# A change to a kernel

A Trainium2 kernel in raw Bass. Each change is traced through the code before it is run; then its result is given, and at the end why.

## The inputs

From the reference program:

~~~python
kernel_name = 'mk_prb_d1_jaxref_r8_4b669b'
~~~

The reference program's inputs, by name, type and shape:

~~~text
L0_attn_x: float32 [16, 512, 128]
L0_attn_W_qkv: float32 [128, 3072]
L0_attn_b_qkv: float32 [3072]
L0_attn_W_out: float32 [1024, 128]
L0_attn_b_out: float32 [128]
L0_ffn_wqkv: float32 [2, 128, 1536]
L0_ffn_q_scale: float32 [2, 64]
L0_ffn_k_scale: float32 [2, 64]
L0_ffn_wo: float32 [2, 512, 128]
L0_ffn_ln_g: float32 [2, 128]
L0_ffn_ln_b: float32 [2, 128]
L0_ffn_w1: float32 [2, 128, 682]
L0_ffn_b1: float32 [2, 682]
L0_ffn_w2: float32 [2, 341, 128]
L0_ffn_b2: float32 [2, 128]
~~~

## The kernel

This version passes the check below. Parts that the changes do not touch are left out, as marked.

~~~python
import itertools
import numpy as np
from contextlib import ExitStack
import concourse.bass as bass
from concourse import mybir
F32 = mybir.dt.float32
F32R = mybir.dt.float32r
BF16 = mybir.dt.bfloat16
ALU = mybir.AluOpType
ACT = mybir.ActivationFunctionType
AX = mybir.AxisListType
BATCH, SEQ, DIM = 16, 512, 128
P = 128
TILES = SEQ // P
HEAD = 64
HEADS = 16
PAIRS = HEADS * HEAD // P
WINDOW = 64
DEPTH = 2
LHEADS = 8
LPAIRS = LHEADS * HEAD // P
INNER = LHEADS * HEAD
HID = int(DIM * 4 * 2 / 3)
HID_CHUNKS = [(c, min(P, HID - c)) for c in range(0, HID, P)]
BAND = P + WINDOW
BLOCK = WINDOW
BLOCKS = SEQ // BLOCK
QK_SCALE = 8.0
EPS = 1e-5
MASK_ROW = 16000.0
MASK_CAUSAL = -5.0
MASK_BAND = -float(2.0 ** 110)
CAUSAL_AT = [0, 512, 1024, 896]
CAUSAL_USES = [(0, 512, [(0, 0)]), (512, 512, [(1, 0), (3, 384)]), (1024, 256, [(2, 0)])]
MAX_USES = [[(0, 0), (1, P)], [(2, 0)], [(3, 0)]]
A_ROUND = [("a_proj", 1), ("a_st", 0), ("a_ot", -1), ("a_max", 1), ("a_out", -1), ("a_pv", 0, 0),
           ("a_neg", 1), ("a_pv", 0, 1)]
F_ROUND = [("f_st", 0), ("f_max", 1), ("f_ot", -1), ("f_pv", 0, 0), ("f_neg", 1), ("f_pv", 0, 1)]
F_FRONT = [("f_q", 0), ("f_k", 0), ("f_v", 0), ("f_q", 1), ("f_qt", 0), ("f_k", 1), ("f_kt", 0), ("f_v", 1),
           ("f_q", 2), ("f_qt", 1), ("f_k", 2), ("f_kt", 1), ("f_v", 2), ("f_q", 3), ("f_qt", 2), ("f_k", 3), ("f_kt", 2),
           ("f_v", 3), ("f_qt", 3), ("f_kt", 3)]
RING = 8
def both(us):
    return [("pe", u, (), (2 * k, 2 * k + 1), ()) for k, u in enumerate(us)]
STEPS = {
    "norm": [("sp", 4.0, (), (), ()), ("dve", 2.0, (0,), (), ()), ("pool", 1.0, (1,), (), ()), ("dve", 1.4, (2,), (), ())],
    "xt": [("pe", 0.52, (), (0,), ()), ("act", 0.65, (0,), (), ()), ("dve", 0.75, (1,), (), (0,))],
    "a_proj": [("pe", 0.8, (), (0,), ()), ("pe", 0.74, (), (1,), ()), ("act", 0.72, (0,), (), (0,)), ("act", 0.72, (1,), (), (1,))],
    "a_v": [("pe", 0.86, (), (0,), ()), ("act", 0.62, (0,), (), (0,))],
    "a_max": both([0.22, 0.18, 0.24]) + [("dve", us, (b // 2,), (), (b,)) for b, us in enumerate((0.74, 0.74, 0.52, 0.52, 0.62, 0.62))],
    "a_neg": [("pe", 0.23, (), (0,), ()), ("act", 0.62, (0,), (), (0,))],
    "a_st": both([1.28, 1.28, 0.64]) + [("act", us, (b // 2,), (), (b,)) for b, us in enumerate((0.72, 0.6, 0.6, 0.6, 0.4, 0.4))],
    "a_pv": [("pe", 1.22, (), (0,), ()), ("dve", 0.65, (0,), (), (0,))],
    "a_ot": [("pe", 0.46, (), (0,), ()), ("act", 0.74, (0,), (), (0,))],
    "a_out": [("pe", 0.89, (), (0,), ()), ("dve", 0.74, (0,), (), (0,))],
    "f_first": [("pe", 0.52, (), (0,), ()), ("act", 1.25, (0,), (), (0,))],
    "f_q": [("pe", 0.89, (), (0,), ()), ("act", 0.62, (0,), (), ()), ("dve", 1.55, (1,), (), (0,)), ("dve", 0.7, (), (), ()),
            ("dve", 0.7, (), (), ()), ("pool", 2.45, (3,), (), ()), ("pool", 1.05, (4,), (), ())],
    "f_k": [("pe", 0.89, (), (0,), ()), ("act", 0.62, (0,), (), ()), ("dve", 1.55, (1,), (), (0,)), ("dve", 0.7, (), (), ()),
            ("pool", 2.3, (3,), (), ()), ("pool", 1.25, (2,), (), ()), ("pool", 1.05, (5,), (), ())],
    "f_v": [("pe", 0.87, (), (0,), ()), ("act", 1.8, (0,), (), (0,))],
    "f_qt": [("pe", 0.45, (), (0,), ()), ("act", 0.62, (0,), (), (0,))],
    "f_kt": [("pe", 0.45, (), (0,), ()), ("act", 0.62, (0,), (), (0,))],
    "f_max": both([0.2, 0.18]) + [("dve", 0.67, (b // 2,), (), (b,)) for b in range(4)],
    "f_neg": [("pe", 0.25, (), (0,), ()), ("act", 0.62, (0,), (), (0,))],
    "f_st": both([1.5]) + [("act", 0.62, (0,), (), (b,)) for b in range(2)],
    "f_pv": [("pe", 0.64, (), (0,), ()), ("dve", 0.65, (0,), (), (0,))],
    "f_ot": [("pe", 0.46, (), (0,), ()), ("act", 0.62, (0,), (), (0,))],
    "f_wo": [("pe", 3.45, (), (0,), ()), ("dve", 1.45, (0,), (), (0,))],
    "f_mean": [("pe", 0.87, (), (0,), ()), ("act", 1.25, (0,), (), (0,))],
    "f_var": [("pe", 0.9, (), (0,), ()), ("dve", 0.15, (0,), (), (0,)), ("pool", 0.95, (1,), (), ())],
    "f_rep": [("pe", 1.0, (), (0,), ()), ("dve", 0.8, (0,), (), (0,)), ("act", 0.75, (1,), (), ())],
    "f_gate": [("pe", 0.9, (), (k,), ()) for k in range(3)] + [("act", us, (k,), (), (k,)) for k, us in enumerate((2.0, 0.7, 0.6))],
    "f_up": [("pe", 0.9, (), (0,), ()), ("dve", 0.78, (0,), (), (0,))],
    "f_down": [("pe", 2.6, (), (0,), ()), ("dve", 1.55, (0,), (), (0,))],
    "out": [("pe", 1.82, (), (0,), ()), ("dve", 0.75, (0,), (), (0,))]}
TILING = {"a_max": "rows", "a_st": "rows", "f_max": "rows", "f_st": "rows", "a_pv": "columns", "f_pv": "columns"}
CHANGE = 0.09
HOP = {"pe": 0.15, "act": 0.1, "dve": 0.15, "pool": 0.2, "sp": 0.1}
def rounds(steps, pairs, layer=()):
    return [(step[0], *layer, r + step[1], *step[2:]) for r in range(-1, pairs + 1) for step in steps
            if 0 <= r + step[1] < pairs]
def attention_round(r):
    out = []
    for step in A_ROUND:
        task = (step[0], r + step[1], *step[2:])
        if 0 <= task[1] < PAIRS:
            out.append(task)
            if task[0] == "a_proj" and task[1] % 2 == 0:
                out.append(("a_v", task[1] // 2, 0))
            elif task[0] == "a_max" and task[1] % 2 == 0:
                out.append(("a_v", task[1] // 2, 1))
    return out
def layer_tasks(l):
    start = [("norm",), ("f_first",)] if l == 0 else []
    tail = [(kind, l) for kind in ("f_wo", "f_mean", "f_var", "f_rep", "f_gate")] + [("f_up", l, j) for j in range(len(HID_CHUNKS))]
    return start + [(kind, l, t) for kind, t in F_FRONT] + rounds(F_ROUND, LPAIRS, (l,)) + tail + [("f_down", l)] + \
        ([("out",)] if l == DEPTH - 1 else [])
ATTENTION = [("xt",)] + [task for r in range(-1, PAIRS + 1) for task in attention_round(r)]
A_FRONT = ("xt", "a_proj", "a_v", "a_max", "a_neg")
STREAMS = [layer_tasks(0), layer_tasks(1), [task for task in ATTENTION if task[0] in A_FRONT],
           [task for task in ATTENTION if task[0] not in A_FRONT]]
LAST_UP = len(HID_CHUNKS) - 1
def pair_before(i, kind, p, *rest):
    return [(i, (kind, p, *rest), 0) if p >= 0 else (i - 1, (kind, p + PAIRS, *rest), 0)]
# ... lines 106 to 123 left out
        first = [(i, ("f_first",) if at[0] == 0 else ("f_down", 0), 99)]
# ... lines 125 to 146 left out
def holds(kind, k):
    return {("f_q", 1): [("f_k", 3)], ("f_k", 1): [("f_q", 3)], ("f_q", 2): [("f_k", 5)], ("f_k", 2): [("f_q", 4)],
            ("f_q", 4): [("f_k", 6)], ("f_k", 5): [("f_q", 6)], ("f_q", 6): [("f_qt", 0)], ("f_k", 6): [("f_kt", 0)],
            ("a_st", 3): [("a_pv", 0)], ("f_st", 1): [("f_pv", 0)], ("a_ot", 1): [("a_out", 0)]}.get((kind, k), [])
LAST_OF = {kind: len(steps) - 1 for kind, steps in STEPS.items()}
CLAIMS = {kind: 1 + max((b for *_, claims, _ in steps for b in claims), default=-1) for kind, steps in STEPS.items()}
ON_PE = {kind: sum(us for engine, us, *_ in steps if engine == "pe") for kind, steps in STEPS.items()}
class Course:
    def __init__(self, idle, tiling, engines, slots, used, done, latest, at, before):
        self.tiling = tiling
        self.idle, self.engines, self.slots, self.used = idle, engines, slots, used
        self.done, self.latest, self.at, self.before = done, latest, at, before
# ... lines 159 to 167 left out
        for k, (engine, us, after, claims, freed) in enumerate(STEPS[task[0]]):
# ... lines 169 to 184 left out
    def after(self, i, task, at, idle, engines, ends, read):
        slots = list(self.slots)
        for slot, t in read:
            slots[slot] = t
        done = {**self.done, (i, task): ends}
        done.pop((i - 3, task), None)
        return Course(idle, TILING.get(task[0]) if ON_PE[task[0]] else self.tiling, engines, slots, self.used + CLAIMS[task[0]], done, {**self.latest, task[0]: ends}, at,
                      (self.before, (i, task)))
def least_idle(width, offsets, spread, weight):
    share = []
    for part in STREAMS:
# ... lines 196 to 226 left out
ORDER = least_idle(40, (0.0, 1.4, 1.1, 1.2), 0.2, 0.05)
PLACE = {event: k for k, event in enumerate(ORDER)}
assert len(PLACE) == len(ORDER) == BATCH * sum(len(part) for part in STREAMS)
def earlier(i, task, which):
    for k in range(PLACE[i, task] - 1, -1, -1):
        if which(ORDER[k][1]):
            return ORDER[k]
    return None, None
def before_it(i, task, other):
    return earlier(i, task, lambda t: t == other)[0]
def numbered(marks):
    return [(event, m) for event in ORDER for m in marks.get(event[1][0], ())]
class Signal:
    def __init__(self, sem, marks):
        self.sem = sem
        self.at = {name: k + 1 for k, name in enumerate(numbered(marks))}
    def now(self, i, task, mark):
        return self.at[(i, task), mark]
    def wait(self, engine, i, task, mark):
        if i is not None:
            engine.wait_ge(self.sem, self.now(i, task, mark))
class Ring:
    def __init__(self, banks, filled, read, marks):
        self.banks, self.filled, self.read = banks, filled, read
        n = len(banks)
        self.use = {name: (k % n, k // n + 1) for k, name in enumerate(numbered(marks))}
    def slot(self, i, task, mark):
        return self.use[(i, task), mark][0]
    def bank(self, i, task, mark):
        return self.banks[self.slot(i, task, mark)]
    def wait_filled(self, engine, i, task, mark):
        if i is not None:
            slot, n = self.use[(i, task), mark]
            engine.wait_ge(self.filled[slot], n)
    def wait_read(self, engine, i, task, mark):
        if i is not None:
            slot, n = self.use[(i, task), mark]
            engine.wait_ge(self.read[slot], n)
    def latest(self, i, task, uses):
        last = {}
        for other, mark in uses:
            j = before_it(i, task, other)
            slot, n = self.use[(j, other), mark]
            last[slot] = max(last.get(slot, 0), n)
        return last
    def wait_all_read(self, engine, i, task, uses):
        for slot, n in self.latest(i, task, uses).items():
            engine.wait_ge(self.read[slot], n)
    def claim(self, engine, i, task, mark, after=()):
        return self.claims(engine, i, task, [mark], after)[0]
    def claims(self, engine, i, task, marks, after=()):
        last = self.latest(i, task, after)
        for mark in marks:
            slot, n = self.use[(i, task), mark]
            last[slot] = max(last.get(slot, 0), n - 1)
        for slot, n in last.items():
            if n > 0:
                engine.wait_ge(self.read[slot], n)
        return [self.bank(i, task, mark) for mark in marks]
    def raise_filled(self, ins, i, task, mark):
        ins.then_inc(self.filled[self.slot(i, task, mark)], 1)
    def raise_read(self, ins, i, task, mark):
        ins.then_inc(self.read[self.slot(i, task, mark)], 1)
# ... lines 290 to 304 left out
def prenorm_attention_and_local_transformer(nc, x, W_qkv, b_qkv, W_out, b_out, wqkv, q_scale, k_scale,
                                            wo, ln_g, ln_b, w1, b1, w2, b2, rope, out):
    ctx = ExitStack()
    with ctx:
        def sb(name, shape, dt=F32):
            return ctx.enter_context(nc.sbuf_tensor(name, shape, dt))
        def sem(name):
            return ctx.enter_context(nc.semaphore(name))
        Wqkv = [sb(f"Wqkv_{s}", [P, 3 * HEADS * HEAD], F32R) for s in ("hi", "lo")]
        Wout = sb("Wout", [P, PAIRS, DIM])
        Lqkv = [sb(f"Lqkv{l}", [P, 3 * INNER]) for l in range(DEPTH)]
        Lwo = [sb(f"Lwo{l}", [P, LPAIRS, DIM]) for l in range(DEPTH)]
        Lw1 = [sb(f"Lw1{l}", [P, 2 * HID]) for l in range(DEPTH)]
        Lw2 = [sb(f"Lw2{l}", [P, len(HID_CHUNKS), DIM]) for l in range(DEPTH)]
        bqkv = sb("bqkv", [P, 3 * PAIRS])
        bout = sb("bout", [P, 1])
        lng, lnb = sb("lng", [P, DEPTH]), sb("lnb", [P, DEPTH])
        b1s = sb("b1s", [P, DEPTH, 2, len(HID_CHUNKS)])
        b2s = sb("b2s", [P, DEPTH])
        rope_t = sb("rope_t", [P, DEPTH, 4, TILES, HEAD])
        ident = sb("ident", [P, P])
        identb = sb("identb", [P, P], BF16)
        mask_row = sb("mask_row", [P, P], BF16)
        future_k = sb("future_k", [P, P], BF16)
        band = sb("band", [P, 2, BAND], BF16)
        row_of = sb("row_of", [P, 2, P], BF16)
        future = sb("future", [P, SEQ], BF16)
        later_k = sb("later_k", [P, P], BF16)
        ahead = sb("ahead", [P, SEQ], BF16)
        no_key = sb("no_key", [P, BLOCK], BF16)
        masked_last = sb("masked_last", [P, P], BF16)
        minus_first = sb("minus_first", [P, P], BF16)
        masked_first = sb("masked_first", [P, P], BF16)
        minus_half = sb("minus_half", [P, LHEADS])
        center = sb("center", [P, P])
        mean_of = sb("mean_of", [P, 2])
        x_res = sb("x_res", [P, TILES, DIM])
        x_rows = sb("x_rows", [P, TILES, DIM])
        xT = [sb(f"xT_{s}", [P, SEQ], F32R) for s in ("hi", "lo")]
        lT = sb("lT", [P, SEQ])
# ... lines 345 to 355 left out
        neg = [sb(f"neg{b}", [P, TILES, P], BF16) for b in range(2)]
        negT = [sb(f"negT{b}", [P, SEQ], BF16) for b in range(2)]
        probs = [sb(f"probs{b}", [P, 1280]) for b in range(2)]
        Oa = sb("Oa", [P, TILES, P])
        OaT = sb("OaT", [P, SEQ])
        rec_a = sb("rec_a", [P, TILES])
        aT = sb("aT", [P, SEQ])[:, :]
        aT_sum = sb("aT_sum", [P, SEQ])[:, :]
        Qf = [sb(f"Qf{l}", [P, LPAIRS, SEQ]) for l in range(DEPTH)]
        K_padded = [sb(f"Kf{l}", [P, BLOCK + LPAIRS * SEQ]) for l in range(DEPTH)]
        Kf = [part[:, BLOCK:].rearrange("p (c n) -> p c n", c=LPAIRS) for part in K_padded]
        Vf = [sb(f"Vf{l}", [P, TILES, LHEADS, HEAD + 1]) for l in range(DEPTH)]
        V_shifted = [sb(f"V_shifted{l}", [P, TILES, LHEADS, HEAD + 1]) for l in range(DEPTH)]
        negf = [sb(f"negf{b}", [P, TILES, P], BF16) for b in range(2)]
        negfT = [sb(f"negfT{b}", [P, SEQ], BF16) for b in range(2)]
        lprobs = [sb(f"lprobs{b}", [P, SEQ]) for b in range(2)]
        Of = sb("Of", [P, TILES, P])
        scales = Qf[1][:, 3, :].rearrange("p (l k d) -> p l k d", l=DEPTH, k=4)
        staging = [part[:, 0:3, :].rearrange("p c n -> p (c n)") for part in (Kf[1], Qf[1])]
        kn = sb("kn", [P, INNER])
        rec_f = sb("rec_f", [P, TILES])
        scratch = sb("scratch", [P, 4, SEQ])
        qn = sb("qn", [P, INNER])
        qkn = [qn[:, :], kn[:, :]]
        ss = [sb(f"ss{s}", [P, LHEADS]) for s in range(2)]
        ssc = sb("ssc", [P, LHEADS])
        rnorm = [sb(f"rnorm{s}", [P, LHEADS]) for s in range(2)]
        squares, turn_a, turn_b, turned = (scratch[:, k] for k in range(4))
        ff = sb("ff", [P, 3, SEQ])
        gate = [ff[:, j] for j in range(3)]
        squared, centred, scaled = (ff[:, j] for j in range(3))
        out_a = yT[:, :].rearrange("p (t d) -> p t d", t=TILES)
        OfT = Qf
        GLU = sb("GLU", [P, len(HID_CHUNKS), SEQ])
        below = GLU[:, 0, :].bitcast(BF16)[:, 0:SEQ]
        banks = [ctx.enter_context(nc.psum_tensor(f"bank{k}", [P, 512], F32)) for k in range(8)]
        psum = Ring(banks[0:RING], [sem(f"bank{k}_filled") for k in range(RING)],
                    [sem(f"bank{k}_read") for k in range(RING)], dict(
            a_proj="qk", a_v="v", a_neg="m", a_ot="o", a_out="u", f_first="h", f_q="q", f_k="k", f_v="v", f_qt="q", f_kt="k", f_neg="m", f_ot="o",
            f_wo="w", f_mean="c", f_var="v", f_rep="r", f_gate=(0, 1, 2), f_up="a", f_down="w", out="t", xt="x",
            a_max=[(u, j) for u in range(3) for j in range(2)], f_max=[(u, j) for u in range(2) for j in range(2)],
            a_st=[(u, j) for u in range(3) for j in range(2)], f_st=[(0, j) for j in range(2)],
            a_pv="v", f_pv="v"))
        xt_ready = Signal(sem("xt_ready"), dict(xt="x"))
        lt_ready = Signal(sem("lt_ready"), dict(f_rep="h"))
# ... lines 401 to 409 left out
        x_loaded, x_again, stored = (sem(name) for name in ("x_loaded", "x_again", "stored"))
        params, consts, tables, halved = (sem(name) for name in ("params", "consts", "tables", "halved"))
        whole = [sem(f"whole{k}") for k in range(2)]
        bias_in = sem("bias_in")
# ... lines 414 to 417 left out
        HALF = [slice(j * HEAD, (j + 1) * HEAD) for j in range(2)]
        heads = lambda ap: ap.rearrange("p (h d) -> p h d", d=HEAD)
        tiles_of = lambda ap: ap.rearrange("p (t n) -> p t n", t=TILES)
        block = ctx.enter_context(nc.Block())
        @block.sync
        def _(sp):
            count = 0
            def load(dst, row, done):
                sp.dma_start(dst, x[row].rearrange("a (t p) d -> p (a t) d", p=P)).then_inc(done, 16)
            def param(dst, src):
                nonlocal count
                sp.dma_start(dst, src, allow_slow_non_contiguous=True).then_inc(params, 16)
                count += 16
            def turn_tables(l):
                hh = HEAD // 2
                for kind in range(4):
                    sp.dma_start(rope_t[:, l, kind, :, :], rope[kind].rearrange("(t p) d -> p t d", p=P)).then_inc(rope_in[l], 16)
                for s, src in enumerate((q_scale, k_scale)):
                    for kind, at, n, frm in ((2 * s, 0, HEAD, 0), (2 * s + 1, 0, hh, hh), (2 * s + 1, hh, hh, 0)):
                        sp.dma_start(scales[:, l, kind, at:at + n],
                                     src[l:l + 1, frm:frm + n].broadcast_to([P, n])).then_inc(rope_in[l], 16)
            def weights(l):
                sp.dma_start(Lwo[l][:, :, :], wo[l].rearrange("(c p) n -> p c n", p=P)).then_inc(whole[l], 16)
                sp.dma_start(Lw1[l][:, :], w1[l]).then_inc(whole[l], 16)
                for j, (c, n) in enumerate(HID_CHUNKS):
                    sp.dma_start(Lw2[l][0:n, j, :], w2[l, c:c + n, :]).then_inc(whole[l], 16)
            load(x_res[:, :, :], slice(0, 1), x_loaded)
            sp.dma_start(Lqkv[0][:, :], wqkv[0]).then_inc(whole_qkv[0], 16)
            turn_tables(0)
            for k, part in enumerate(staging):
                sp.dma_start(part, W_qkv[:, k * PIECE:(k + 1) * PIECE]).then_inc(staged[k], 16)
            for j in range(PAIRS // 4):
                sp.dma_start(bqkv[:, 12 * j:12 * (j + 1)], b_qkv.rearrange("(c p) -> p c", p=P)[:, 12 * j:12 * (j + 1)],
                             allow_slow_non_contiguous=True).then_inc(bias_in, 16)
            sp.wait_ge(consts, CONSTS)
            for part in range(2):
                rows = slice(part * HEAD, (part + 1) * HEAD)
                for k in range(2):
                    of = slice(k * HEAD, (k + 1) * HEAD)
                    sp.dma_start(row_of[rows, k, :], mask_row[of, :]).then_inc(halved, 16)
                sp.dma_start(later_k[rows, :], future_k[HEAD:P, :]).then_inc(halved, 16)
                sp.dma_start(ahead[rows, :], below[0:BLOCK, :]).then_inc(halved, 16)
            for part in negf:
                sp.dma_start(part[BLOCK:P, :, :], part[0:BLOCK, :, :]).then_inc(halved, 16)
            weights(0)
            sp.dma_start(Wout[:, :, :], W_out.rearrange("(c p) n -> p c n", p=P)).then_inc(whole[0], 16)
            param(bout[:, :], b_out.rearrange("(p a) -> p a", a=1))
            param(lng[:, :], ln_g.rearrange("l p -> p l"))
            param(lnb[:, :], ln_b.rearrange("l p -> p l"))
            param(b2s[:, :], b2.rearrange("l p -> p l"))
            for l in range(DEPTH):
                for half in range(2):
                    for j, (c, m) in enumerate(HID_CHUNKS):
                        at = half * HID + c
                        param(b1s[0:m, l, half, j:j + 1], b1[l, at:at + m].rearrange("(p a) -> p a", a=1))
            assert count == PARAMS, count
            sp.dma_start(Lqkv[1][:, :], wqkv[1]).then_inc(whole_qkv[1], 16)
            turn_tables(1)
            weights(1)
            sp.sem_inc(stored, 16)
            psum.wait_filled(sp, 0, ("xt",), "x")
            load(x_res[:, :, :], slice(1, 2), x_loaded)
            for i in range(BATCH):
                psum.wait_read(sp, i - 1 if i else None, ("out",), "t")
                load(x_rows[:, :, :], slice(i, i + 1), x_again)
                if i + 2 < BATCH:
                    psum.wait_filled(sp, i + 1, ("xt",), "x")
                    load(x_res[:, :, :], slice(i + 2, i + 3), x_loaded)
                psum.wait_read(sp, i, ("out",), "t")
                sp.dma_start(out[slice(i, i + 1)].rearrange("a (t p) d -> p (a t) d", p=P), out_a).then_inc(stored, 16)
            sp.wait_ge(stored, 16 * BATCH + 16)
        @block.gpsimd
        def _(pool):
            g = nc.gpsimd
            made = [0]
            def const(ins):
                made[0] += 1
                ins.then_inc(consts, 1)
                pool.wait_ge(consts, made[0])
            def select(m, compare, fill, base, pattern, by_row):
                const(g.affine_select(out=m, in_=m, compare_op=compare, fill=fill, base=base, pattern=pattern,
                                      channel_multiplier=by_row))
            def make_early():
                const(g.memset(ident[:, :], 0.0))
                select(ident[:, :], ALU.not_equal, 1.0, 0, [[-1, P]], 1)
                const(g.memset(minus_half[:, :], -0.5))
                for r in resid:
                    const(g.memset(r[:, :], 0.0))
                assert made[0] == EARLY
            def make_rest():
                const(g.tensor_copy(identb[:, :], ident[:, :]))
                const(g.memset(mask_row[:, :], 0.0))
                select(mask_row[:, :], ALU.not_equal, MASK_ROW, 0, [[-1, P]], 1)
                const(g.memset(future[:, :], 0.0))
                select(future[:, SEQ - P:SEQ], ALU.is_ge, MASK_ROW * MASK_CAUSAL, 0, [[-1, P]], 1)
                const(g.memset(future_k[:, :], 0.0))
                select(future_k[:, :], ALU.is_ge, MASK_CAUSAL, 0, [[1, P]], -1)
                const(g.memset(band[:, :, :], 0.0))
                const(g.memset(band[:, 0, 0:WINDOW], MASK_BAND))
                select(band[:, :, :], ALU.is_ge, MASK_BAND, 0, [[0, 2], [1, BAND]], -1)
                select(band[:, :, :], ALU.is_ge, MASK_BAND, WINDOW, [[0, 2], [-1, BAND]], 1)
                const(g.memset(below, 0.0))
                select(below.rearrange("p (b n) -> p b n", n=BLOCK), ALU.is_ge, MASK_BAND, 0, [[0, BLOCKS], [1, BLOCK]], -1)
                const(g.memset(no_key[:, :], MASK_BAND))
                const(g.memset(masked_last[:, :], 0.0))
                for part in HALF:
                    select(masked_last[:, 0:HEAD], ALU.not_equal, MASK_ROW, -part.start, [[-1, HEAD]], 1)
                    select(masked_last[:, :], ALU.not_equal, -1.0, 1 - part.stop, [[0, P]], 1)
                for part in K_padded:
                    const(g.memset(part[:, 0:BLOCK], 0.0))
                for part in V_shifted:
                    const(g.memset(part[:, 0, :, :], 0.0))
                    const(g.memset(part[:, :, :, HEAD:HEAD + 1], 1.0))
                const(g.memset(minus_first[:, :], 0.0))
                const(g.memset(masked_first[:, :], 0.0))
                select(masked_first[:, 0:HEAD], ALU.not_equal, MASK_ROW, 0, [[-1, HEAD]], 1)
                select(masked_first[:, 0:HEAD], ALU.not_equal, MASK_ROW, -HEAD, [[-1, HEAD]], 1)
                for part in HALF:
                    for rows in (minus_first, masked_first):
                        const(g.memset(rows[part.start:part.start + 1, :], -1.0))
                for b in range(2):
                    const(g.memset(Va[b][:, :, :, HEAD:HEAD + 1], 1.0))
                for part in Vf:
                    const(g.memset(part[:, :, :, HEAD:HEAD + 1], 1.0))
                const(g.memset(center[:, :], -1.0 / DIM))
                select(center[:, :], ALU.not_equal, 1.0 - 1.0 / DIM, 0, [[-1, P]], 1)
                const(g.memset(mean_of[:, :], 1.0 / DIM))
                for b in range(2):
                    const(g.memset(neg[b][:, :, :], 0.0))
                    select(neg[b][:, :, :].rearrange("p t (j r) -> p (t j) r", j=2), ALU.is_ge, MASK_CAUSAL, 0, [[0, 2 * TILES], [-1, HEAD]], 1)
                    const(g.memset(negf[b][:, :, :], 0.0))
                    select(negf[b][:, :, :].rearrange("p t (j r) -> p (t j) r", j=2), ALU.is_ge, MASK_BAND, 0, [[0, 2 * TILES], [1, HEAD]], -1)
                assert made[0] == CONSTS, made[0]
            make_early()
            for i, task in ORDER:
                kind = task[0]
                if (i, task) == (0, ("f_first",)):
                    make_rest()
                if kind == "norm":
                    norm_ready.wait(pool, i, task, "e")
                    g.tensor_tensor(rstd[:, :], var_eps[:, :], minus_half[:, 0:TILES], ALU.pow).then_inc(rstd_ready.sem, 1)
# ... lines 559 to 581 left out
        def _(act):
            a = nc.scalar
            def alone(i, task, mark, dst, src, func=ACT.Copy, **kw):
                psum.wait_filled(act, i, task, mark)
                psum.raise_read(a.activation(dst, src, func, **kw), i, task, mark)
            for i, task in ORDER:
                kind = task[0]
                if kind == "xt":
                    if i == 0:
                        for k in range(WPIECES):
                            act.wait_ge(staged[k // 3], 16)
                            a.activation(Wqkv[0][:, k * SEQ:(k + 1) * SEQ], staging[k // 3][:, k % 3 * SEQ:(k % 3 + 1) * SEQ],
                                         ACT.Copy).then_inc(split_hi, 1)
                        act.wait_ge(bias_in, 16 * (PAIRS // 4))
                    other = ("a_proj", PAIRS - 1)
# ... lines 597 to 599 left out
                    psum.wait_filled(act, i, task, "x")
                    a.activation(xT[0][:, :], psum.bank(i, task, "x")[:, :], ACT.Copy).then_inc(xt_ready.sem, 1)
                elif kind == "a_proj":
                    p = task[1]
# ... lines 604 to 644 left out
                elif kind == "f_first":
# ... lines 646 to 648 left out
                    psum.wait_filled(act, i, task, "h")
                    a.activation(resid[0][HALF[0], 0:SEQ], psum.bank(i, task, "h")[HALF[0], :], ACT.Copy)
                    psum.raise_read(a.activation(resid[0][HALF[1], 1:SEQ + 1], psum.bank(i, task, "h")[HALF[1], :], ACT.Copy), i,
                                    task, "h")
                elif kind in ("f_q", "f_k"):
                    c = kind[2]
                    j0, t0 = earlier(i, task, lambda t: t[0] in ("f_q", "f_k"))
                    sums_ready.wait(act, j0, t0, j0 is not None and t0[0][2])
                    psum.wait_filled(act, i, task, c)
                    a.activation(squares, psum.bank(i, task, c)[:, :], ACT.Square).then_inc(squares_ready.sem, 1)
                elif kind == "f_v":
                    j0, t0 = earlier(i, task, lambda t: t == ("f_pv", task[1], LPAIRS - 1, 1))
                    psum.wait_filled(act, j0, t0, "v")
                    psum.wait_filled(act, i, task, "v")
                    _, l, t = task
                    bank = heads(psum.bank(i, task, "v"))
                    a.activation(V_shifted[l][HALF[1], t, :, 0:HEAD], bank[HALF[0]], ACT.Copy)
                    if t + 1 < TILES:
                        a.activation(V_shifted[l][HALF[0], t + 1, :, 0:HEAD], bank[HALF[1]], ACT.Copy)
                    psum.raise_read(a.activation(Vf[l][:, t, :, 0:HEAD], bank, ACT.Copy), i, task, "v")
                elif kind in ("f_qt", "f_kt"):
                    _, l, t = task
                    c = kind[2]
                    if i == 0 and l == 1 and t == 0:
                        act.wait_ge(split_lo, WPIECES)
                        act.wait_ge(tables, 4 * DEPTH)
                    j0, t0 = earlier(i, task, lambda t: t == ("f_wo", l))
                    psum.wait_filled(act, j0, t0, "w")
                    alone(i, task, c, (Qf if c == "q" else Kf)[l][:, :, t * P:(t + 1) * P],
                          psum.bank(i, task, c)[:, :].rearrange("p (c n) -> p c n", n=P))
                elif kind == "f_ot":
                    alone(i, task, "o", OfT[task[1]][:, task[2], :], psum.bank(i, task, "o")[:, :])
                elif kind == "f_mean":
                    j0, t0 = earlier(i, task, lambda t: t[0] == "f_up" and t[2] == LAST_UP)
                    psum.wait_read(act, j0, t0, "a")
                    psum.wait_filled(act, i, task, "c")
                    a.activation(centred, psum.bank(i, task, "c")[:, :], ACT.Copy)
                    psum.raise_read(a.activation(squared, psum.bank(i, task, "c")[:, :], ACT.Square), i, task, "c")
                elif kind == "f_rep":
# ... lines 688 to 702 left out
        def _(dve):
            v = nc.vector
            def turned_tables(l):
                dve.wait_ge(rope_in[l], 16 * 10)
                for kind in range(4):
                    v.tensor_tensor(rope_t[:, l, kind], rope_t[:, l, kind],
                                    scales[:, l, kind:kind + 1, :].broadcast_to([P, TILES, HEAD]), ALU.mult).then_inc(tables, 1)
                dve.wait_ge(tables, 4 * (l + 1))
# ... lines 711 to 726 left out
            for i, task in ORDER:
# ... lines 728 to 732 left out
                elif kind == "xt":
                    if i == 0:
# ... lines 735 to 739 left out
                        dve.wait_ge(split_lo, WPIECES)
                        dve.wait_ge(consts, CONSTS)
                    xt_ready.wait(dve, i, task, "x")
                    psum.raise_read(v.tensor_tensor(xT[1][:, :], psum.bank(i, task, "x")[:, :], xT[0][:, :].bitcast(F32),
# ... lines 744 to 757 left out
                elif kind == "f_max":
                    p = task[2]
                    if i == 0 and task == ("f_max", 0, 0):
                        dve.wait_ge(halved, HALVED)
                    j0, t0 = earlier(i, task, lambda t: t[0] == "f_neg" and t[2] % 2 == p % 2)
                    psum.wait_filled(dve, j0, t0, "m")
# ... lines 764 to 797 left out
                    def table(term, a, b):
                        return rope_t[:, l, 2 * s + term, t, a:b].unsqueeze(1).broadcast_to([P, LHEADS, b - a])
# ... lines 800 to 879 left out
        def _(pe):
            mm = nc.tensor.matmul
            pe.wait_ge(consts, EARLY)
            def product(dst, left, right):
                mm(dst, left[0], right[0], start=True, stop=False)
                mm(dst, left[1], right[0], start=False, stop=False)
                return mm(dst, left[0], right[1], start=False, stop=True)
            def transposes(i, task, mark, src, after=()):
                bank = psum.claim(pe, i, task, mark, after)
                for t in range(TILES):
                    ins = nc.tensor.transpose(bank[:, t * P:(t + 1) * P], src(t), ident[:, :])
                psum.raise_filled(ins, i, task, mark)
            def tile(t):
                return slice(t * P, (t + 1) * P)
            def leading(ap):
                return ap.bitcast(BF16).rearrange("p (n two) -> p n two", two=2)[:, :, 1]
            for i, task in ORDER:
# ... lines 897 to 918 left out
                elif kind == "a_max":
                    p = task[1]
                    psum.wait_all_read(pe, i, task, [(("a_proj", p), m) for m in "qk"])
                    Q, K = leading(Qa[p % 2][:, :]), leading(Ka[p % 2][:, :])
# ... lines 923 to 949 left out
                elif kind in ("a_neg", "f_neg"):
                    if i == 0 and task in (("a_neg", 0), ("f_neg", 0, 0)):
                        pe.wait_ge(consts, CONSTS)
                    src, other, u = (neg, "a_max", 2) if kind == "a_neg" else (negf, "f_max", 1)
                    bank = psum.claim(pe, i, task, "m", [((other, *task[1:]), (k, 1)) for k in range(u + 1)])[:, :].bitcast(BF16)
# ... lines 955 to 957 left out
                elif kind == "a_st":
                    p = task[1]
                    if p == 0 and i == 0:
                        pe.wait_ge(halved, HALVED)
                    after = [(("a_proj", p), "q"), (("a_proj", p), "k"), (("a_neg", p), "m")]
                    for u, (_, _, uses) in enumerate(CAUSAL_USES):
                        bank = psum.claims(pe, i, task, [(u, j) for j in range(2)], after if u == 0 else [])
                        for k, at in uses:
                            end = at + SEQ - k * P
                            queries = slice(k * P, SEQ)
                            for j in range(2):
                                mm(bank[j][:, at:end], Ka[p % 2][HALF[j], tile(k)], Qa[p % 2][HALF[j], queries],
                                   start=True, stop=False)
                            if k < TILES - 1:
                                for j in range(2):
                                    mm(bank[j][:, at + P:end], minus_first[HALF[j], :], negT[p % 2][HALF[j], (k + 1) * P:SEQ],
                                       start=False, stop=False)
                            for j in range(2):
                                mm(bank[j][:, at:at + P], masked_first[HALF[j], :], negT[p % 2][HALF[j], tile(k)],
                                   start=False, stop=False)
                            last = [mm(bank[j][:, at:at + P], row_of[HALF[j], 1, :], later_k[HALF[j], :],
                                       start=False, stop=True) for j in range(2)]
                        for j in range(2):
                            psum.raise_filled(last[j], i, task, (u, j))
                elif kind == "f_st":
                    _, l, p = task
                    if i == 0 and task == ("f_st", 0, 0):
                        pe.wait_ge(halved, HALVED)
                    after = [(("f_neg", l, p), "m")]
                    if p == 0:
                        after += [((f"f_{m}t", l, t), m) for t in range(TILES) for m in "qk"]
                    bank = psum.claims(pe, i, task, [(0, j) for j in range(2)], after)
                    for j in range(2):
                        mm(bank[j][:, :], row_of[HALF[j], 1, :], ahead[HALF[j], :], start=True, stop=False)
                    for j in range(2):
                        mm(bank[j][:, 0:BLOCK], row_of[HALF[j], 0, :], no_key[HALF[j], :], start=False, stop=False)
                    for b in range(BLOCKS):
                        keys = slice(p * SEQ + b * BLOCK, p * SEQ + (b + 2) * BLOCK)
                        queries = slice(b * BLOCK, (b + 1) * BLOCK)
                        for j in range(2):
                            mm(bank[j][:, queries], K_padded[l][HALF[j], keys], Qf[l][HALF[j], p, queries],
                               start=False, stop=False)
                    last = [mm(bank[j][:, :], masked_last[HALF[j], :], negfT[p % 2][HALF[j], :], start=False, stop=True)
                            for j in range(2)]
                    for j in range(2):
                        psum.raise_filled(last[j], i, task, (0, j))
                elif kind == "a_pv":
                    p, j = task[1], task[2]
                    bank = psum.claim(pe, i, task, "v", [(("a_v", p // 2, half), "v") for half in range(2)] +
                                      [(("a_st", p), (u, j)) for u in range(3)])
                    for t in range(TILES):
                        for k in range(t + 1):
                            at = CAUSAL_AT[k] + (t - k) * P
                            for part in HALF:
                                ins = mm(bank[part, t * (HEAD + 1):(t + 1) * (HEAD + 1)],
                                         probs[j][:, at + part.start:at + part.stop],
                                         Va[p // 2 % 2][:, k, 2 * (p % 2) + j, :], start=(k == 0), stop=(k == t))
                    psum.raise_filled(ins, i, task, "v")
                elif kind == "f_pv":
                    _, l, p, j = task
                    after = [(("f_st", l, p), (0, j))]
                    if p == 0 and j == 0:
                        after += [(("f_v", l, t), "v") for t in range(TILES)]
                    bank = psum.claim(pe, i, task, "v", after)
                    for b in range(BLOCKS):
                        t = b // 2
                        V = (Vf if b % 2 else V_shifted)[l]
                        ins = mm(bank[HALF[b % 2], t * (HEAD + 1):(t + 1) * (HEAD + 1)], lprobs[j][:, b * BLOCK:(b + 1) * BLOCK],
                                 V[:, t, 2 * p + j, :], start=True, stop=True)
                    psum.raise_filled(ins, i, task, "v")
                elif kind == "a_ot":
                    transposes(i, task, "o", lambda t: Oa[:, t, :], [(("a_pv", task[1], 1), "v")])
                elif kind == "f_ot":
                    transposes(i, task, "o", lambda t: Of[:, t, :], [(("f_pv", task[1], task[2], 1), "v")])
                elif kind == "a_out":
                    p = task[1]
# ... lines 1034 to 1036 left out
                    bank = psum.claim(pe, i, task, "u")
                    psum.raise_filled(mm(bank[:, :], Wout[:, p, :], OaT[:, :], start=True, stop=True), i, task, "u")
                elif kind == "f_first":
                    norm_ready.wait(pe, i, ("norm",), "n")
# ... lines 1041 to 1079 left out
                elif kind == "f_rep":
                    rstd_ready.wait(pe, i, ("f_var", task[1]), "p")
                    bank = psum.claim(pe, i, task, "r")
                    for t in range(TILES):
                        ins = mm(bank[:, tile(t)], lrstd[:, t:t + 1].broadcast_to([P, P]), ident[:, :], start=True, stop=True)
                    psum.raise_filled(ins, i, task, "r")
                elif kind == "f_gate":
                    l = task[1]
                    lt_ready.wait(pe, i, ("f_rep", l), "h")
                    for j, (c, m) in enumerate(HID_CHUNKS):
                        bank = psum.claim(pe, i, task, j)
                        psum.raise_filled(mm(bank[0:m, :], Lw1[l][:, HID + c:HID + c + m], lT[:, :], start=True, stop=True), i, task, j)
                elif kind == "f_up":
                    _, l, j = task
                    c, m = HID_CHUNKS[j]
                    bank = psum.claim(pe, i, task, "a")
                    psum.raise_filled(mm(bank[0:m, :], Lw1[l][:, c:c + m], lT[:, :], start=True, stop=True), i, task, "a")
                elif kind == "f_down":
                    l = task[1]
                    bank = psum.claim(pe, i, task, "w", [(("f_up", l, LAST_UP), "a")])
                    for j, (c, m) in enumerate(HID_CHUNKS):
                        ins = mm(bank[:, :], Lw2[l][0:m, j, :], GLU[0:m, j, :], start=(j == 0), stop=(j == LAST_UP))
                    psum.raise_filled(ins, i, task, "w")
                elif kind == "out":
                    other = ("a_out", PAIRS - 1)
                    psum.wait_read(pe, before_it(i, task, other), other, "u")
                    bank = psum.claim(pe, i, task, "t", [(("f_down", DEPTH - 1), "w")])
                    for t in range(TILES):
                        mm(bank[:, tile(t)], aT[:, tile(t)], ident[:, :], start=True, stop=False)
                        ins = mm(bank[:, tile(t)], yT[:, tile(t)], ident[:, :], start=False, stop=True)
                    psum.raise_filled(ins, i, task, "t")
PARAMS = 16 * (4 + DEPTH * 2 * len(HID_CHUNKS))
CONSTS = 54
HALVED = 16 * 10
WPIECES = 3 * HEADS * HEAD // SEQ
PIECE = 3 * HEADS * HEAD // 2
EARLY = 3 + 3
WHOLE = [16 * (3 - l + len(HID_CHUNKS)) for l in range(DEPTH)]
_INS = ["L0_attn_x", "L0_attn_W_qkv", "L0_attn_b_qkv", "L0_attn_W_out", "L0_attn_b_out", "L0_ffn_wqkv",
        "L0_ffn_q_scale", "L0_ffn_k_scale", "L0_ffn_wo", "L0_ffn_ln_g", "L0_ffn_ln_b", "L0_ffn_w1", "L0_ffn_b1",
        "L0_ffn_w2", "L0_ffn_b2"]
def kernel(**inputs):
# ... lines 1122 to 1124 left out
    from concourse.bass_utils import run_bass_kernel_spmd as _run
    nc = _bacc.Bacc("TRN2", target_bir_lowering=False, num_devices=1, dynamic_dma_scratch_size=1024)
    arrays, args = {}, []
    for name in _INS:
        a = _np.ascontiguousarray(inputs[name])
        arrays[f"in_{name}"] = a
        args.append(nc.dram_tensor(f"in_{name}", a.shape, _mybir.dt.from_np(a.dtype), kind="ExternalInput").ap())
    rope = rope_tables()
    arrays["in_rope"] = rope
    args.append(nc.dram_tensor("in_rope", rope.shape, _mybir.dt.float32, kind="ExternalInput").ap())
    out = nc.dram_tensor("out_0", (BATCH, SEQ, DIM), _mybir.dt.float32, kind="ExternalOutput").ap()
# ... lines 1136 to 1139 left out
~~~

## The check

Each version is built for the chip and then run in the instruction-level simulator with its race detector on. The run must end, and the outputs must be finite and agree with the reference within bounds. A version can fail by a data race, a semaphore race, a deadlock, NaN or inf, wrong values, a read of memory that it has not written, or a refusal by the build. The simulator fills memory that was never written with NaN and refuses most reads of bytes that still belong to an earlier tile.

## Change 1, to the kernel above

~~~diff
--- before.py
+++ after.py
@@ -63,7 +63,7 @@
     "f_kt": [("pe", 0.45, (), (0,), ()), ("act", 0.62, (0,), (), (0,))],
     "f_max": both([0.2, 0.18]) + [("dve", 0.67, (b // 2,), (), (b,)) for b in range(4)],
     "f_neg": [("pe", 0.25, (), (0,), ()), ("act", 0.62, (0,), (), (0,))],
-    "f_st": both([1.5]) + [("act", 0.62, (0,), (), (b,)) for b in range(2)],
+    "f_st": both([1.55]) + [("act", 0.62, (0,), (), (b,)) for b in range(2)],
     "f_pv": [("pe", 0.64, (), (0,), ()), ("dve", 0.65, (0,), (), (0,))],
     "f_ot": [("pe", 0.46, (), (0,), ()), ("act", 0.62, (0,), (), (0,))],
     "f_wo": [("pe", 3.45, (), (0,), ()), ("dve", 1.45, (0,), (), (0,))],
@@ -332,7 +332,7 @@
         later_k = sb("later_k", [P, P], BF16)
         ahead = sb("ahead", [P, SEQ], BF16)
         no_key = sb("no_key", [P, BLOCK], BF16)
-        masked_last = sb("masked_last", [P, P], BF16)
+        masked = [sb(f"masked_{s}", [P, P], BF16) for s in ("even", "odd")]
         minus_first = sb("minus_first", [P, P], BF16)
         masked_first = sb("masked_first", [P, P], BF16)
         minus_half = sb("minus_half", [P, LHEADS])
@@ -362,10 +362,9 @@
         aT = sb("aT", [P, SEQ])[:, :]
         aT_sum = sb("aT_sum", [P, SEQ])[:, :]
         Qf = [sb(f"Qf{l}", [P, LPAIRS, SEQ]) for l in range(DEPTH)]
-        K_padded = [sb(f"Kf{l}", [P, BLOCK + LPAIRS * SEQ]) for l in range(DEPTH)]
-        Kf = [part[:, BLOCK:].rearrange("p (c n) -> p c n", c=LPAIRS) for part in K_padded]
+        Kf = [sb(f"Kf{l}", [P, LPAIRS, SEQ]) for l in range(DEPTH)]
         Vf = [sb(f"Vf{l}", [P, TILES, LHEADS, HEAD + 1]) for l in range(DEPTH)]
-        V_shifted = [sb(f"V_shifted{l}", [P, TILES, LHEADS, HEAD + 1]) for l in range(DEPTH)]
+        V_crossed = [sb(f"V_crossed{l}", [P, TILES, LHEADS, HEAD + 1]) for l in range(DEPTH)]
         negf = [sb(f"negf{b}", [P, TILES, P], BF16) for b in range(2)]
         negfT = [sb(f"negfT{b}", [P, SEQ], BF16) for b in range(2)]
         lprobs = [sb(f"lprobs{b}", [P, SEQ]) for b in range(2)]
@@ -388,6 +387,7 @@
         OfT = Qf
         GLU = sb("GLU", [P, len(HID_CHUNKS), SEQ])
         below = GLU[:, 0, :].bitcast(BF16)[:, 0:SEQ]
+        of_odd = GLU[:, 1, :].bitcast(BF16)[:, 0:SEQ]
         banks = [ctx.enter_context(nc.psum_tensor(f"bank{k}", [P, 512], F32)) for k in range(8)]
         psum = Ring(banks[0:RING], [sem(f"bank{k}_filled") for k in range(RING)],
                     [sem(f"bank{k}_read") for k in range(RING)], dict(
@@ -458,7 +458,7 @@
                 sp.dma_start(later_k[rows, :], future_k[HEAD:P, :]).then_inc(halved, 16)
                 sp.dma_start(ahead[rows, :], below[0:BLOCK, :]).then_inc(halved, 16)
             for part in negf:
-                sp.dma_start(part[BLOCK:P, :, :], part[0:BLOCK, :, :]).then_inc(halved, 16)
+                sp.dma_start(part[BLOCK:P, :, :], tiles_of(of_odd)[0:BLOCK, :, :]).then_inc(halved, 16)
             weights(0)
             sp.dma_start(Wout[:, :, :], W_out.rearrange("(c p) n -> p c n", p=P)).then_inc(whole[0], 16)
             param(bout[:, :], b_out.rearrange("(p a) -> p a", a=1))
@@ -517,15 +517,19 @@
                 select(band[:, :, :], ALU.is_ge, MASK_BAND, 0, [[0, 2], [1, BAND]], -1)
                 select(band[:, :, :], ALU.is_ge, MASK_BAND, WINDOW, [[0, 2], [-1, BAND]], 1)
                 const(g.memset(below, 0.0))
-                select(below.rearrange("p (b n) -> p b n", n=BLOCK), ALU.is_ge, MASK_BAND, 0, [[0, BLOCKS], [1, BLOCK]], -1)
+                by_block = below.rearrange("p (t two n) -> p t two n", two=2, n=BLOCK)
+                select(by_block[:, :, 0, :], ALU.is_ge, MASK_BAND, 0, [[0, TILES], [-1, BLOCK]], 1)
+                select(by_block[:, :, 1, :], ALU.is_ge, MASK_BAND, 0, [[0, TILES], [1, BLOCK]], -1)
+                const(g.memset(of_odd, 0.0))
+                select(of_odd.rearrange("p (t r) -> p t r", r=HEAD), ALU.is_ge, MASK_BAND, 0, [[0, 2 * TILES], [1, HEAD]], -1)
                 const(g.memset(no_key[:, :], MASK_BAND))
-                const(g.memset(masked_last[:, :], 0.0))
-                for part in HALF:
-                    select(masked_last[:, 0:HEAD], ALU.not_equal, MASK_ROW, -part.start, [[-1, HEAD]], 1)
-                    select(masked_last[:, :], ALU.not_equal, -1.0, 1 - part.stop, [[0, P]], 1)
-                for part in K_padded:
-                    const(g.memset(part[:, 0:BLOCK], 0.0))
-                for part in V_shifted:
+                for first, rows in zip((1, 0), masked):
+                    const(g.memset(rows[:, :], 0.0))
+                    for part in HALF:
+                        select(rows[:, 0:HEAD], ALU.not_equal, MASK_ROW, first - part.start, [[-1, HEAD]], 1)
+                    for part in HALF:
+                        select(rows[:, :], ALU.not_equal, -1.0, 1 - part.stop, [[0, P]], 1)
+                for part in V_crossed:
                     const(g.memset(part[:, 0, :, :], 0.0))
                     const(g.memset(part[:, :, :, HEAD:HEAD + 1], 1.0))
                 const(g.memset(minus_first[:, :], 0.0))
@@ -546,7 +550,7 @@
                     const(g.memset(neg[b][:, :, :], 0.0))
                     select(neg[b][:, :, :].rearrange("p t (j r) -> p (t j) r", j=2), ALU.is_ge, MASK_CAUSAL, 0, [[0, 2 * TILES], [-1, HEAD]], 1)
                     const(g.memset(negf[b][:, :, :], 0.0))
-                    select(negf[b][:, :, :].rearrange("p t (j r) -> p (t j) r", j=2), ALU.is_ge, MASK_BAND, 0, [[0, 2 * TILES], [1, HEAD]], -1)
+                    select(negf[b][:, :, :].rearrange("p t (j r) -> p (t j) r", j=2), ALU.is_ge, MASK_BAND, -1, [[0, 2 * TILES], [-1, HEAD]], 1)
                 assert made[0] == CONSTS, made[0]
             make_early()
             for i, task in ORDER:
@@ -662,9 +666,9 @@
                     psum.wait_filled(act, i, task, "v")
                     _, l, t = task
                     bank = heads(psum.bank(i, task, "v"))
-                    a.activation(V_shifted[l][HALF[1], t, :, 0:HEAD], bank[HALF[0]], ACT.Copy)
+                    a.activation(V_crossed[l][HALF[0], t, :, 0:HEAD], bank[HALF[0]], ACT.Copy)
                     if t + 1 < TILES:
-                        a.activation(V_shifted[l][HALF[0], t + 1, :, 0:HEAD], bank[HALF[1]], ACT.Copy)
+                        a.activation(V_crossed[l][HALF[1], t + 1, :, 0:HEAD], bank[HALF[1]], ACT.Copy)
                     psum.raise_read(a.activation(Vf[l][:, t, :, 0:HEAD], bank, ACT.Copy), i, task, "v")
                 elif kind in ("f_qt", "f_kt"):
                     _, l, t = task
@@ -990,15 +994,17 @@
                     for j in range(2):
                         mm(bank[j][:, :], row_of[HALF[j], 1, :], ahead[HALF[j], :], start=True, stop=False)
                     for j in range(2):
-                        mm(bank[j][:, 0:BLOCK], row_of[HALF[j], 0, :], no_key[HALF[j], :], start=False, stop=False)
+                        mm(bank[j][:, 0:BLOCK], row_of[HALF[j], 1, :], no_key[HALF[j], :], start=False, stop=False)
                     for b in range(BLOCKS):
-                        keys = slice(p * SEQ + b * BLOCK, p * SEQ + (b + 2) * BLOCK)
-                        queries = slice(b * BLOCK, (b + 1) * BLOCK)
+                        keys = slice(b * BLOCK, (b + 1) * BLOCK)
+                        queries = slice(b * BLOCK, min((b + 2) * BLOCK, SEQ))
                         for j in range(2):
-                            mm(bank[j][:, queries], K_padded[l][HALF[j], keys], Qf[l][HALF[j], p, queries],
+                            mm(bank[j][HALF[b % 2], queries], Kf[l][HALF[j], p, keys], Qf[l][HALF[j], p, queries],
                                start=False, stop=False)
-                    last = [mm(bank[j][:, :], masked_last[HALF[j], :], negfT[p % 2][HALF[j], :], start=False, stop=True)
-                            for j in range(2)]
+                    blocks_of = lambda ap: ap.rearrange("p (t two n) -> p t two n", two=2, n=BLOCK)
+                    for odd in range(2):
+                        last = [mm(blocks_of(bank[j][:, :])[:, :, odd, :], masked[odd][HALF[j], :],
+                                   blocks_of(negfT[p % 2][HALF[j], :])[:, :, odd, :], start=False, stop=(odd == 1)) for j in range(2)]
                     for j in range(2):
                         psum.raise_filled(last[j], i, task, (0, j))
                 elif kind == "a_pv":
@@ -1021,7 +1027,7 @@
                     bank = psum.claim(pe, i, task, "v", after)
                     for b in range(BLOCKS):
                         t = b // 2
-                        V = (Vf if b % 2 else V_shifted)[l]
+                        V = (Vf if b % 2 else V_crossed)[l]
                         ins = mm(bank[HALF[b % 2], t * (HEAD + 1):(t + 1) * (HEAD + 1)], lprobs[j][:, b * BLOCK:(b + 1) * BLOCK],
                                  V[:, t, 2 * p + j, :], start=True, stop=True)
                     psum.raise_filled(ins, i, task, "v")
@@ -1109,7 +1115,7 @@
                         ins = mm(bank[:, tile(t)], yT[:, tile(t)], ident[:, :], start=False, stop=True)
                     psum.raise_filled(ins, i, task, "t")
 PARAMS = 16 * (4 + DEPTH * 2 * len(HID_CHUNKS))
-CONSTS = 54
+CONSTS = 60
 HALVED = 16 * 10
 WPIECES = 3 * HEADS * HEAD // SEQ
 PIECE = 3 * HEADS * HEAD // 2
~~~

### Trace

1. The hunks in order.
   - STEPS `f_st` cost goes from 1.5 to 1.55, an input of the order search.
   - `masked_last` becomes two [P, P] BF16 tiles, `masked[0]` and `masked[1]`.
   - `K_padded` goes and `Kf` is allocated directly as [P, 4, 512]. `V_shifted` is renamed `V_crossed`.
   - `of_odd` is a new view of `GLU[:, 1, :]`.
   - The DMAs into `negf[64:128]` read `of_odd`, on semaphore `halved`.
   - The Pool constants change: `below`, `of_odd`, `masked`, no K padding, and a new `negf` pattern.
   - ACT `f_v` writes other halves of `V_crossed`.
   - PE `f_st` has a new score layout, and `f_pv` takes `V_crossed`.
   - `CONSTS` goes from 54 to 60.

2. Cost 1.55. `ORDER` may change, and with it every count. `Signal.at` and `Ring.use` number events from `ORDER`, and Pool, ACT, DVE and PE loop over the same `ORDER`, so waits and increments move together. The body of `least_idle` is left out. The printed assertion still requires every event once. Nothing printed ties a semaphore count to the old cost.

3. Does `CONSTS` match? `below` had one select and now has two: +1. `of_odd` adds a memset and a select: +2. `masked_last` took 1 + 4 = 5; two tiles of 1 + 2 + 2 take 10: +5. Two K memsets go: -2. The sum is +6, so 54 + 6 = 60, and `assert made[0] == CONSTS` holds. `HALVED` stays 2·(2+1+1) + 2 = 10 DMAs, which is 160.

4. Layout of the scores. Key block b now writes `bank[j][HALF[b % 2], queries]` for queries of blocks b and b+1.
   - b = 0: rows 0..63, columns 0..127.
   - b = 3: rows 64..127, columns 192..319.
   - b = 7: `min(576, 512)`, so columns 448..511 on rows 64..127.

   An even query block therefore has its own keys in rows 0..63 and the previous block in rows 64..127. An odd block has the previous in rows 0..63 and its own in rows 64..127. Query block 0 gets no score in rows 64..127; those cells come from `ahead` with `start=True` over all 512 columns and 128 rows, so none is unwritten.

5. V against this layout. Even b uses `V_crossed[:, t]`: rows 0..63 come from `bank[HALF[0]]` of tile t, which is block 2t. Rows 64..127 come from `bank[HALF[1]]` of tile t-1, written to index `t + 1`, which is block 2t-1. Odd b uses `Vf[:, t]`: blocks 2t and 2t+1. Both agree with step 4. For t = 0, rows 64..127 are never copied; `memset(part[:, 0, :, :], 0.0)` and the ones column supply finite bytes. The guard `t + 1 < TILES` stops at index 3, so no bounds are passed. The `f_v` wait on the last `f_pv` of that layer remains for reuse.

6. Masks in rows 64..127. `row_of[., 1, :]` has its diagonal at columns 64..127, so it adds 16000·rhs[r] to output row 64+r.
   - Even blocks of `below` keep `p - n >= 0` and fill query n > key p. That is the previous-block window edge, distance 64+n-p > 64.
   - Odd blocks keep `n - p >= 0`, the causal edge of the own block.
   - `no_key` through `row_of[., 1, :]` masks rows 64..127 of block 0, exactly where no previous block exists.

   A cell can take both masks: 2·2^110·16000 ≈ 4.2e37. Times 8 that is 3.3e38, still below fp32's maximum.

7. Masks in rows 0..63, even blocks. `masked[0]` with first = 1 fills where r = p - start + 1: contraction row 0 carries key 1, row 62 carries key 62+1. Could the second half's select corrupt row 63? With start 64, p = 63 gives r = 0, so `rows[63, 0]` becomes 16000. The later loop writes -1.0 on p = 63 and p = 127 across all columns, which erases it; the two loops run one after the other. `negf` for queries p < 64 fills where `-1 - r + p < 0`, that is r >= p, or key r+1 > p: causal. Key 0 needs no mask.

8. Row 63 is now also filled with MASK_BAND in `negf`, since 63 >= p. That row multiplies -1.0 and would give +2^110 if it survived. The old `masked_last` put -1.0 on the same rows 63 and 127, so columns 63 and 127 of `negf` are the ones that carry the maximum from `f_max`. The DVE lines writing them are left out, but the old form needed a value there for every query and tile, and four bank reads per `f_max` fit that. DVE's `dve.wait_ge(halved, HALVED)` at `("f_max", 0, 0)` puts its writes after the constants and DMAs.

9. Rows 0..63, odd blocks. Queries 64..127 of `negf` come from `tiles_of(of_odd)[0:BLOCK]`, shape [64, 4, 128] on both sides. `of_odd` fills p > r: query later than key offset in the previous block, the window edge. `masked[1]` with first = 0 maps row r to key r. Row 63 is never masked there, so losing it to the maximum costs nothing.

10. Are the GLU bytes safe? `of_odd` is Pool-written before `consts` reaches 60; SP waits for that, then DMAs raise `halved`. DVE's `f_up` evacuation is the visible step that fills GLU, and DVE has already waited for `halved` at `f_max`. Chunk 1 gets the same order as `below` in chunk 0.

11. PSUM bits. The PSUM page says a first matmul clears the bank on the quadrants it writes, and later ones add where the bit is set. `ahead` sets all columns in all four quadrants, so each 64-row write adds. The final pair writes 4×64 columns at stride 128, first even, then odd; together they cover 512 once. Even columns never see `stop=True`; the PSUM page measures `last_mm` as without effect on hardware, and that the simulator accepts this too is likely.

12. PE tiles. The new score matmuls have K = 64 at partition 64j and M = 64 at 0 or 64, legal 32-multiples. Different row tiles of one tiling mode may not write the same quadrant of a bank at once; row half j always writes `bank[j]`, two ring slots. Different column tiles in one bank touch disjoint partitions. The filled increment sits on `last[j]` of the odd pass, and the TensorE page has matmuls complete in program order, so the earlier ones have landed. Operands remain fp32 with fp32 and BF16 with BF16.

13. Leftovers. `staging` slices `part[:, 0:3, :]` of a contiguous `Kf[1]`: 1536 columns, as before. No printed line still names `K_padded`, `V_shifted` or `masked_last`. SBUF use falls slightly.

14. Weighing. The riskiest new access is the band fill in row 63 of `negf`, closed by the -1.0 row that requires a maximum there and by the `halved` wait before DVE's writes. Next is the reuse of `GLU[:, 1]`, closed by the same wait. Residual doubt lies in the left-out search and DVE lines. The forecast is a pass.

Verdict before the run: it passes the check (chance of passing: 88 in 100).

### Result

The version passed the check.

## Why change 1 passed

A near version produced NaN or inf:

~~~text
NonfiniteError: dt.float32@bank1_set:[[512, 128], [1, 512]]_acted has 256 nonfinite elements, 0.390625%
~~~

From that version to this one:

~~~diff
--- before.py
+++ after.py
@@ -528,4 +528,5 @@
                     for part in HALF:
                         select(rows[:, 0:HEAD], ALU.not_equal, MASK_ROW, first - part.start, [[-1, HEAD]], 1)
+                    for part in HALF:
                         select(rows[:, :], ALU.not_equal, -1.0, 1 - part.stop, [[0, P]], 1)
                 for part in V_crossed:
~~~

The easiest place to break is `masked[0]`. With `first = 1`, the second half's diagonal select has base 1 - 64, so it fills where r = p - 63. Its first hit is partition 63, column 0, a row belonging to the first half. That row must be -1.0 throughout. The separate second `for part in HALF:` writes the -1.0 rows after both diagonals, so the 16000 at `[63, 0]` is overwritten. With `first = 0` the second diagonal starts at partition 64 and does not reach row 63; each half's own hit at column 63 of its last row is overwritten by -1.0 in either version.

In the near version one loop held both selects. Row 63 got -1.0 in the first pass, then 16000 in column 0 in the second. Output row 0 of the j = 0 bank, in even query blocks, then received 16000 times row 63 of `negfT` where the kept version subtracts it. That is one row by 4 × 64 columns, or 256 cells, and 256 of 128 × 512 is 0.390625%: exactly the message's count. The "acted" bank suggests the exponential overflowed; likely, since the DVE lines that write the maximum into that row are left out.

The deciding rule comes from the code: selects run in order and the later fill wins. `const` makes Pool wait for each one.

The trace in hindsight. The forecast was right. Step 7 decided it: it computed that p = 63 gives r = 0, put 16000 at `rows[63, 0]`, and found the later loop that erases it. Step 3's sum recounts to 1 + 2 + 5 - 2 = 6. Step 14 ranked the band fill in row 63 first instead of step 7's collision, though both depend on the same -1.0 row. Steps 2, 8 and 10 leaned partly on left-out lines: the order search, the DVE maximum and the DVE writes into `GLU`. The pass settles those doubts for the simulator; no chip run is shown.

To carry over. When a diagonal fill is shifted by one row for one half of a constant tile, compute its first and last hit against the other half's special row, and check which of the overlapping writes comes last.
